# A change to a kernel

A Trainium2 kernel in raw Bass. Each change is traced through the code before it is run; then its result is given, and at the end why.

## The inputs

From the reference program:

~~~python
kernel_name = 'mk_conv_attn_hybrid_d2_conv_nchw256_r4_d4c63b'
~~~

The reference program's inputs, by name, type and shape:

~~~text
x: float32 [4, 64, 16, 16]
L0_conv_proj1_w: float32 [64, 64]
L0_conv_proj1_b: float32 [64]
L0_conv_conv0_w: float32 [64, 1, 5, 5]
L0_conv_conv0_b: float32 [64]
L0_conv_inproj_w: float32 [64, 64]
L0_conv_inproj_b: float32 [64]
L0_conv_dw_w: float32 [64, 1, 3, 3]
L0_conv_dw_b: float32 [64]
L0_conv_ln_g: float32 [64]
L0_conv_ln_b: float32 [64]
L0_conv_off_w: float32 [64, 144]
L0_conv_off_b: float32 [144]
L0_conv_mask_w: float32 [64, 72]
L0_conv_mask_b: float32 [72]
L0_conv_outproj_w: float32 [64, 64]
L0_conv_outproj_b: float32 [64]
L0_conv_conv_w: float32 [64, 64]
L0_conv_conv_b: float32 [64]
L0_conv_proj2_w: float32 [64, 64]
L0_conv_proj2_b: float32 [64]
L1_attn_att_w: float32 [192]
L1_attn_z_w: float32 [64, 128]
L1_attn_z_b: float32 [64]
L1_attn_r_w: float32 [64, 128]
L1_attn_r_b: float32 [64]
L1_attn_f_w: float32 [64, 128]
L1_attn_f_b: float32 [64]
L1_ffn_router_w: float32 [8, 64]
L1_ffn_w1: float32 [8, 64, 64]
L1_ffn_b1: float32 [8, 64]
L1_ffn_w2: float32 [8, 64, 64]
L1_ffn_b2: float32 [8, 64]
~~~

## The kernel

This version passes the check below. Parts that the changes do not touch are left out, as marked.

~~~python
from contextlib import ExitStack
import concourse.bass as bass
from concourse import mybir
ALU = mybir.AluOpType
ACT = mybir.ActivationFunctionType
AX_X = mybir.AxisListType.X
F32 = mybir.dt.float32
BF16 = mybir.dt.bfloat16
I32 = mybir.dt.int32
P = 128
B, C, H, W = 4, 64, 16, 16
BL = 2
BH = B // BL
HW = H * W
N = BL * HW
IT = HW // P
G, GC, K3 = 8, 8, 3
NPT = K3 * K3
XL = 4
XQ = W // XL
XG = XL * G
VW = XL * C
OM = 3 * G * NPT
E = 8
EP = E // 2
K5 = 5
UP, HP = W + 4, W + 2
VP = W + 4
VWX = XL + 4
ROWS = ((0, 1, 3, 2, 4), (0, 1, 3, 2, 4))
# ... lines 31 to 33 left out
AR = 3
POOLED = (3, 4)
WARM = {"projection": 8, "conv5": 2, "weights": 8, "close_l0": 2, "route": 4}
QB = 4
PARTS = 3
FIELDS = [
    ("proj1", P), ("w5", 25), ("w3", 9), ("b_proj1", 1), ("b_conv0", 1), ("b_dw", 1), ("g_ln", 1), ("b_ln", 1),
    ("eps", 1), ("one", 1), ("minus_one", 1), ("b_proj2", 1), ("b_outproj", 1), ("b_conv", 1), ("wb", 1), ("wc", 1),
    ("b_z", 1), ("b_r", 1), ("b_f", 1), ("b1", EP), ("later", 2), ("ident2", C),
    ("ident", P), ("wa", BH), ("center", P), ("mean", P),
    ("inproj", C), ("offmask", OM), ("b_row", C + OM),
# ... lines 45 to 47 left out
    ("base", 2 * NPT * XL), ("grid", W),
# ... lines 49 to 56 left out
def conv_attn_moe(nc, A_x, A_w, v_dram, out):
    ctx = ExitStack()
    with ctx:
        def sb(name, shape, dt=F32):
            return ctx.enter_context(nc.sbuf_tensor(name, shape, dt))
        def sem(name):
            return ctx.enter_context(nc.semaphore(name))
        wts = sb("wts", [P, NCOL])
        def w(name, a=0, b=None, p0=0, p1=P):
            at, width = COL[name]
            return wts[p0:p1, at + a:at + (width if b is None else b)]
        def half(bh):
            return bh * 64, bh * 64 + 64
        x_in = sb("x_in", [P, BL, HW])
        ones = sb("ones", [PARTS, P], BF16)
# ... lines 72 to 79 left out
        pick_b = sb("pick_b", [PARTS * E, EP * P], BF16)
        ident_b = sb("ident_b", [P, P], BF16)
        b_row = sb("b_row", [PARTS, C + OM], BF16)
        b_row_rest = sb("b_row_rest", [PARTS, 2, C + OM])
        b_row_part = sb("b_row_part", [PARTS, 2, C + OM], BF16)
        b2_parts = sb("b2_parts", [PARTS * E, PARTS, C], BF16)
        b2_rest = sb("b2_rest", [PARTS * E, 2, C])
# ... lines 87 to 89 left out
        h_dense = sb("h_dense", [P, BL, HW])
        b_dwc = sb("b_dwc", [P, 1])
        ln_room = sb("ln_room", [P, 4 * BL, HW])
        sq, lnv, rstd, xn = (ln_room[:, i * BL:(i + 1) * BL, :] for i in range(4))
# ... lines 94 to 100 stand in the diff
        psum_p = sb("psum_p", [P, BL, XG])
        rsum = sb("rsum", [P, BL, XG])
        hat = sb("hat", [P, BL, K3, 2, NPT * XG])
        o_abs = sb("o_abs", [P, BL, 2 * NPT * XG])
        a5_rows_sb = o_abs[:, :, 0:len(POOLED) * K5 * XG].rearrange("p b (y c) -> p b y c", y=len(POOLED))
        over_sum = sb("over_sum", [P, BL])
        far = sb("far", [1, BL], I32)
        ym = sb("ym", [P, BL, K3, NPT * XG])
        terms = sb("terms", [P, BL, K3, K3, NPT * XG])
        diag_room = terms[:, :, :, :, :].rearrange("p b x y c -> p (b x y c)")
        diag5 = diag_room[:, 0:PE5 * TILE].rearrange("p (k n) -> p k n", k=PE5)
        diag3 = diag_room[:, PE5 * TILE:(PE5 + PE3) * TILE].rearrange("p (k n) -> p k n", k=PE3)
        prod = sb("prod", [P, BL, K5, K5, VW])
# ... lines 114 to 116 left out
        samp = sb("samp", [P, BL, VW])
# ... lines 118 to 121 left out
        s_pos = sb("s_pos", [P, BL, 2, NPT * XG])
        s_hy = sb("s_hy", [P, NPT * XG])
        s_hx = sb("s_hx", [P, NPT * XG])
        s_min = sb("s_min", [P, NPT * XG])
        s_v = sb("s_v", [P, W * C])
        zeros = s_v[:, 0:B * VP * VP * C // P]
        s_term = sb("s_term", [P, VW])
# ... lines 129 to 175 left out
        NT = IT * BH
# ... lines 177 to 179 left out
        k1 = sb("k1", [P, BL, NT])
        p1 = sb("p1", [P, BL, NT, E])
# ... lines 182 to 187 left out
        both = sb("both", [P, BL, NT, E])
# ... lines 189 to 197 left out
        ps = ctx.enter_context(nc.psum_tensor("ps", [P, BL * QB, 512], F32))
        def bank(bl, i):
            return ps[:, bl * QB + i, :]
# ... lines 201 to 234 left out
        sq1_done = sem("sq1_done")
        var1_done = sem("var1_done")
        ln1_done = sem("ln1_done")
        rstd1_done = sem("rstd1_done")
# ... lines 239 to 248 stand in the diff
        psum_done = sem("psum_done")
        a5_copied = sem("a5_copied")
        pool_prod_done = sem("pool_prod_done")
        slabs_done = sem("slabs_done")
# ... lines 253 to 255 left out
        ym_done = sem("ym_done")
        terms_done = sem("terms_done")
        over_done = sem("over_done")
# ... lines 259 to 317 left out
        gelu_done = sem("gelu_done")
        spread_done = sem("spread_done")
        hcmb_done = sem("hcmb_done")
        y_done = sem("y_done")
# ... lines 322 to 328 stand in the diff
        slow_loaded = [sem(f"slow_loaded{bl}") for bl in range(BL)]
        def grid(ap):
            return ap.rearrange("p (y x) -> p y x", y=H)
        def tokens(tile, bl, bh, xl):
            p0, p1_ = half(bh)
            return tile[p0:p1_, bl, xl:HW:XL]
        def row_group(r):
            return r * TILE, r * TILE + TILE
        def tap5_out(r, t):
            o0, o1 = row_group(t)
            return ps[o0:o1, r, :].rearrange("p (b y x) -> p b y x", b=BL, y=H)
        def tap3_out(bl, r, t):
            o0, o1 = row_group(t)
            return grid(ps[o0:o1, QB * (1 - bl) + r, 0:HW])
        def tap5_banks(bl, first, last):
            return ps[:, first:last, bl * HW:(bl + 1) * HW]
        def tap3_banks(bl, first, last):
            at = QB * (1 - bl)
            return ps[:, at + first:at + last, 0:HW]
        def h_ps(bl):
            return ps[:, (QB, 0)[bl], (HW, 0)[bl]:(HW, 0)[bl] + HW]
# ... lines 350 to 356 left out
        def hid_in(bl, ep):
            at = ep % 2 * HW
            return ps[:, bl * QB:bl * QB + BH, at:at + HW]
        def expert(n):
            return n // 4 * 2 + n % 2, n // 2 % BL
        def spread_bank(n):
            return bank(n % 2, 2) if n // 2 != 2 else bank(0, n % 2)
        def slab_bank(bl, r):
            return ps[:, ((2, 3, 6, 7), (0, 1, 5, 7))[bl][r], 0:VW]
# ... lines 366 to 377 stand in the diff
            i, at = (0, first) if first < AR else (1, first - AR)
            return bank(bl, i)[:, at * K5 * XG:(at + last - first) * K5 * XG].rearrange(
                "p (y x c) -> p y x c", x=K5, c=XG)
        block = ctx.enter_context(nc.Block())
        @block.sync
        def _(sp):
            sp.dma_start(x_in[:, :, :], A_x).then_inc(x_loaded, 16)
            for i in (1, 3):
                sp.dma_start(wts[:, CUTS[i]:CUTS[i + 1]], A_w[:, CUTS[i]:CUTS[i + 1]]).then_inc(w_loaded[i], 16)
            sp.wait_ge(zeros_set, 1)
            sp.dma_start(v_dram.rearrange("b y x c -> (b y x c)").rearrange("(p n) -> p n", p=P),
                         zeros[:, :]).then_inc(v_cleared, 16)
            sp.wait_ge(v_cleared, 16)
            for bl in range(BL):
                sp.wait_ge(v_copied, bl + 1)
                for bh in range(BH):
                    p0, p1_ = half(bh)
                    inside = v_dram[BL * bh + bl, 2:2 + H, 2:2 + W, :].rearrange("y (q x) c -> y q (x c)", q=XQ)
# ... lines 396 to 407 stand in the diff
            sp.wait_ge(out_stored, 16 * BL)
        @block.gpsimd
        def _(pool):
            g = nc.gpsimd
            g.memset(upad[:, :, :, :], 0.0).then_inc(pads_zero, 1)
            g.memset(ones[:, :], 1.0).then_inc(ones_set, 1)
# ... lines 414 to 419 left out
            g.tensor_tensor(diag3[:, :, :], ident4[:, :].unsqueeze(1).broadcast_to([P, PE3, TILE]),
                            w("w3", 0, PE3).unsqueeze(2).broadcast_to([P, PE3, TILE]), ALU.mult).then_inc(diag3_set, 1)
            pool.wait_ge(center4_cleared, 1)
            blocks = center4[:, :, :].rearrange("p i c -> p (i c)")
            own = bass.AP(blocks.tensor, blocks.offset, [list(blocks.ap[0]), [C + TILE, 2], [1, TILE]])
            g.tensor_scalar(own, ident4[:, :].unsqueeze(1).broadcast_to([P, 2, TILE]), -1.0 / C, None,
# ... lines 426 to 431 stand in the diff
            left = w("b_row", p1=PARTS)
            for i in range(PARTS - 1):
                if i:
# ... lines 435 to 437 left out
                g.tensor_scalar(b_row_rest[:, i, :], b_row_part[:, i, :], w("later", i, i + 1, 0, PARTS), None,
                                ALU.mult).then_inc(b_row_step, 1)
                pool.wait_ge(b_row_step, 3 * i + 2)
                g.tensor_tensor(b_row_rest[:, i, :], b_row_rest[:, i, :], left, ALU.add).then_inc(b_row_step, 1)
                left = b_row_rest[:, i, :]
            pool.wait_ge(b_row_step, 3 * PARTS - 3)
            g.tensor_copy(b_row[:, :], left).then_inc(b_row_step, 1)
            pool.wait_ge(w_loaded[4], 16)
            g.tensor_copy(pick_b[:, :], w("pick", p1=PARTS * E)).then_inc(pick_set, 1)
            g.tensor_copy(ident_b[:, :], w("ident")).then_inc(pick_set, 1)
            left = w("b2", p1=PARTS * E)
            for i in range(PARTS):
                if i:
                    pool.wait_ge(b2_step, 2 * i)
                g.tensor_copy(b2_parts[:, i, :], left).then_inc(b2_step, 1)
                if i < PARTS - 1:
                    pool.wait_ge(b2_step, 2 * i + 1)
# ... lines 455 to 461 stand in the diff
                weights = a5_rows_sb[:, bl, dy - AR, :].rearrange("p (d x) -> p d x", d=K5)
# ... lines 463 to 469 stand in the diff
            for bl in range(BL):
                pool.wait_ge(far_set, bl + 1)
                is_far = pool.value_load(far[0:1, bl:bl + 1], min_val=0, max_val=1)
# ... lines 473 to 480 stand in the diff
                    g.tensor_tensor(points(pos), points(pos), base, ALU.add)
                    pool.drain()
                    g0 = COL["grid"][0]
                    def hats(dst, axis, coordinate):
                        at = wts[:, bass.ds(g0 + coordinate, 1)].broadcast_to([P, NPT * XG])
                        g.tensor_tensor(dst, s_pos[:, bl, axis, :], at, ALU.subtract)
                        pool.drain()
                        g.tensor_scalar(s_min[:, :], dst, 0.0, None, ALU.min)
                        pool.drain()
                        g.tensor_scalar(dst, dst, 0.0, None, ALU.max)
                        pool.drain()
                        g.tensor_tensor(dst, s_min[:, :], dst, ALU.subtract)
                        pool.drain()
                        g.tensor_scalar(dst, dst, 1.0, 0.0, ALU.add, ALU.max)
                        pool.drain()
                    with pool.Fori(0, H) as y:
                        for bh in range(BH):
                            p0, p1_ = half(bh)
                            row = v_dram[BL * bh + bl].rearrange("y x c -> y (x c)")[bass.ds(y + 2, 1),
                                                                                      2 * C:(2 + W) * C]
                            pool.dma_start(s_v[p0:p1_, :], row.broadcast_to([64, W * C])).then_inc(slow_loaded[bl], 16)
                        hats(s_hy[:, :], 1, y)
                        pool.wait_ge(slow_loaded[bl], 16 * BH * (y + 1))
                        g.tensor_tensor(s_hy[:, :], s_hy[:, :], prob[:, bl, :], ALU.mult)
                        pool.drain()
                        with pool.Fori(0, W) as x:
                            hats(s_hx[:, :], 0, x)
                            g.tensor_tensor(s_hx[:, :], s_hx[:, :], s_hy[:, :], ALU.mult)
                            pool.drain()
                            for a, b, n in ((0, 4, 4), (0, 2, 2), (0, 1, 1), (0, 8, 1)):
                                into = s_hx[:, a * XG:(a + n) * XG]
# ... lines 512 to 527 left out
            for bl in range(BL):
                pool.wait_ge(x2_done, bl + 1)
                pool.wait_ge(t2_done, bl + 1)
                g.tensor_tensor(base_out[:, bl, :], t2[:, bl, :], x2[:, bl, :], ALU.add).then_inc(base_done, 1)
        @block.scalar
        def _(act):
# ... lines 534 to 541 left out
            for bl in range(BL):
                act.wait_ge(proj1_done, bl + 1)
                a.activation(upad[:, bl, 2:2 + H, 2:2 + W], grid(bank(bl, 0)[:, 0:HW]), ACT.Gelu,
                             bias=w("b_proj1")).then_inc(u_ready, 1)
            a.preload_act_table_set(LN_EXP)
            act.wait_ge(taps5_done, 1)
            for bl in range(BL):
                a.activation(by_tap5[:, bl, 0:TG // 2, :], tap5_banks(bl, 0, TG // 2), ACT.Copy).then_inc(out5_act, 1)
# ... lines 550 to 552 left out
            a.activation(b_oc[:, :], bank(1, 2)[:, HW + P:HW + P + 1], ACT.Identity, bias=w("b_conv"))
            a.activation(b_dwc[:, :], bank(1, 2)[:, HW + P + 1:HW + P + 2], ACT.Copy)
            a.activation(router_c[:, :], bank(1, 3)[:, HW + P:HW + P + BH * E], ACT.Copy)
            a.activation(w2c[:, :], bank(1, 3)[:, HW:HW + P], ACT.Copy).then_inc(combos_copied, 1)
            for bl in range(BL):
                act.wait_ge(h_ready, bl + 1)
                a.activation(grid(h_dense[:, bl, :]), hpad[:, bl, 1:1 + H, 1:1 + W], ACT.Copy).then_inc(h_copied, 1)
            for bl in range(BL):
                act.wait_ge(taps3_done, bl + 1)
                a.activation(by_tap3[:, bl, 0:TG // 2, :], tap3_banks(bl, 0, TG // 2), ACT.Copy).then_inc(out3_act, 1)
            def square(bl, src, dst, ready, done, bias=0.0):
                act.wait_ge(ready, bl + 1)
                a.activation(dst[:, bl, :], src, ACT.Square, bias=bias).then_inc(done, 1)
            def inverse_std(bl, log, dst, ready, between, done, src=None):
                act.wait_ge(ready, bl + 1)
                a.activation(log[:, bl, :], bank(bl, 1)[:, 0:HW] if src is None else src, ACT.Ln,
                             bias=w("eps")).then_inc(between, 1)
                act.wait_ge(between, bl + 1)
                a.activation(dst[:, bl, :], log[:, bl, :], ACT.Exp, scale=-0.5).then_inc(done, 1)
# ... lines 572 to 575 left out
            a.preload_act_table(ACT.Gelu)
            for bl in range(BL):
                act.wait_ge(xn_done, bl + 1)
                a.activation(x1[:, bl, :], xn[:, bl, :], ACT.Gelu, bias=w("b_ln"),
# ... lines 580 to 610 stand in the diff
                a.activation(a5_rows_sb[:, bl, :, :].rearrange("p y c -> p (y c)"),
                             bank(bl, 1)[:, 0:len(POOLED) * K5 * XG], ACT.Copy).then_inc(a5_copied, 1)
            def copy_slabs(bl, half_):
                act.wait_ge(slabs_done, bl + 1)
                a.activation(by_slab[:, bl, 2 * half_:2 * half_ + 2, :], slab_pair(bl, half_),
                             ACT.Copy).then_inc(slabs_act, 1)
            def samples(bl):
                act.wait_ge(sT_done, bl + 1)
                a.activation(samp_t[:, bl, :].rearrange("p (q x) -> p x q", x=XL),
                             bank(bl, 3)[:, 0:HW].rearrange("p (x q) -> p x q", x=XL), ACT.Copy).then_inc(sT_copied, 1)
            def copy_tokens(bl):
                act.wait_ge(xtok_done, bl + 1)
                both_it = bank(bl, 2).rearrange("p (t c) -> p t c", t=IT)
                a.activation(a_col[:, bl, :, :], both_it[:, :, P:P + BH], ACT.Copy).then_inc(acol_copied, 1)
                a.activation(xh_tok[:, bl, :, :], both_it[:, :, 0:P], ACT.Copy).then_inc(xtok_copied, 1)
            def softmax_exp(bl):
                act.wait_ge(nbias_done, bl + 1)
                for bh in range(BH):
                    for it in range(IT):
                        a.activation(pr[:, bl, bh * IT + it, :], bank(bl, bh)[:, it * HW:(it + 1) * HW], ACT.Exp,
                                     bias=nbias[:, bl, it, bh:bh + 1],
                                     accum_out=prsum[:, bl, it, bh:bh + 1]).then_inc(exp_done, 1)
            def copy_turned(bl):
                act.wait_ge(pT_done, 2 * bl + 1)
                a.activation(prT[:, bl, 0, :], bank(bl, 0), ACT.Copy).then_inc(pT_copied_act, 1)
            def copy_att(bl):
                act.wait_ge(att_done, bl + 1)
                a.activation(att[:, bl, :], bank(bl, 2)[:, HW:2 * HW], ACT.Copy).then_inc(att_copied, 1)
            def gates(bl):
                act.wait_ge(gates_done, 2 * bl + 1)
                a.activation(rt[:, bl, :], bank(bl, 3)[:, HW:2 * HW], ACT.Tanh, bias=half_rf[:, 0:1],
                             scale=0.5).then_inc(r_done, 1)
                a.activation(zt[:, bl, :], bank(bl, 3)[:, 0:HW], ACT.Tanh, bias=w("b_z")).then_inc(z_done, 1)
# ... lines 644 to 651 stand in the diff
            copy_slabs(0, 0)
            copy_slabs(1, 0)
            samples(0)
            samples(1)
# ... lines 656 to 677 left out
            for bl in range(BL):
                act.wait_ge(gap_done, bl + 1)
                a.activation(lead[:, bl, :], gap[:, bl, :], ACT.Tanh, scale=-0.5).then_inc(lead_done, 1)
            for n in range(EP * BL):
                ep, bl = expert(n)
                act.wait_ge(hid_done, n // 2 + 1)
                a.activation(h_act[:, bl, ep, :].rearrange("p (b n) -> p b n", b=BH), hid_in(bl, ep), ACT.Gelu,
                             bias=w("b1", ep, ep + 1)).then_inc(gelu_done, 1)
        @block.vector
        def _(dve):
# ... lines 688 to 690 left out
            v.tensor_tensor(ident4[:, :], w("ident2", 0, TILE), w("ident2", TILE, C), ALU.add).then_inc(ident4_set, 1)
            dve.wait_ge(ident4_set, 1)
            v.tensor_tensor(diag5[:, :, :], ident4[:, :].unsqueeze(1).broadcast_to([P, PE5, TILE]),
                            w("w5", 0, PE5).unsqueeze(2).broadcast_to([P, PE5, TILE]), ALU.mult).then_inc(diag5_set, 1)
            def taps(bl, first, side, acc, padded, weights, bias, step):
                for n, k in enumerate(range(first, side * side)):
                    src = padded[:, bl, k // side:k // side + H, k % side:k % side + W]
                    if n == 0:
                        v.tensor_scalar(grid(acc[:, bl, :]), src, w(weights, k, k + 1), w(bias), ALU.mult,
                                        ALU.add).then_inc(step, 1)
                    else:
                        dve.wait_ge(step, bl * (side * side - first) + n)
                        v.scalar_tensor_tensor(out=grid(acc[:, bl, :]), in0=src, scalar=w(weights, k, k + 1),
                                               in1=grid(acc[:, bl, :]), op0=ALU.mult, op1=ALU.add).then_inc(step, 1)
            def add_taps(bl):
                dve.wait_ge(conv5_done, bl + 1)
                dve.wait_ge(acc5_step, (bl + 1) * (K5 * K5 - PE5))
                v.tensor_tensor(hpad[:, bl, 1:1 + H, 1:1 + W], grid(h_ps(bl)), grid(acc5[:, bl, :]),
                                ALU.add).then_inc(h_ready, 1)
            for bl in range(BL):
                dve.wait_ge(u_ready, bl + 1)
                taps(bl, PE5, K5, acc5, upad, "w5", "b_conv0", acc5_step)
# ... lines 713 to 721 left out
            def normed1(bl):
                dve.wait_ge(rstd1_done, bl + 1)
                dve.wait_ge(combos_copied, 1)
                v.scalar_tensor_tensor(out=xn[:, bl, :], in0=d1_ps(bl), scalar=b_dwc[:, 0:1], in1=rstd[:, bl, :],
                                       op0=ALU.add, op1=ALU.mult).then_inc(xn_done, 1)
            normed1(0)
            normed1(1)
            for bl in range(BL):
# ... lines 730 to 760 stand in the diff
            def inverse_sums(bl):
                dve.wait_ge(psum_done, bl + 1)
                v.reciprocal(rsum[:, bl, :], psum_p[:, bl, :]).then_inc(rsum_done, 1)
            def copy_slabs(bl, half_):
                dve.wait_ge(slabs_done, bl + 1)
# ... lines 766 to 772 stand in the diff
                v.tensor_tensor(prod[:, bl, dy, :, :].rearrange("p d (x c) -> p d x c", c=GC), win,
                                a5_rows(bl, dy, dy + 1)[:, 0].unsqueeze(3).broadcast_to([P, K5, XG, GC]),
                                ALU.mult).then_inc(prod_done, 1)
            def flags(bl):
                dve.wait_ge(over_total, bl + 1)
                v.tensor_scalar(far[:, bl:bl + 1], bank(bl, 2)[0:1, 0:1], 0.0, None, ALU.is_gt).then_inc(far_set, 1)
            def normalise(bl):
                dve.wait_ge(sum_done, bl + 1)
                dve.wait_ge(rsum_done, bl + 1)
                v.tensor_tensor(samp[:, bl, :].rearrange("p (x c) -> p x c", c=GC),
                                bank(bl, 2)[:, 0:VW].rearrange("p (x c) -> p x c", c=GC),
                                rsum[:, bl, :].unsqueeze(2).broadcast_to([P, XG, GC]), ALU.mult).then_inc(samp_done, 1)
            def gate_u(bl):
# ... lines 786 to 788 left out
                v.scalar_tensor_tensor(out=grid(zu[:, bl, :]), in0=grid(bank(bl, 2)[:, 0:HW]), scalar=b_oc[:, 0:1],
                                       in1=upad[:, bl, 2:2 + H, 2:2 + W], op0=ALU.add,
                                       op1=ALU.mult).then_inc(zu_done, 1)
            def copy_t0(bl):
                dve.wait_ge(t0_done, bl + 1)
                dve.wait_ge(xb_ready, 1)
                v.tensor_tensor(t0[:, bl, :], bank(bl, 2)[:, 0:HW], xb[:, bl, :], ALU.add).then_inc(t0_copied, 1)
            def normed2(bl):
                dve.wait_ge(rstd2_done, bl + 1)
                v.tensor_tensor(xh[:, bl, :], bank(bl, 3)[:, 0:HW], rstd2[:, bl, :], ALU.mult).then_inc(xh_done, 1)
                dve.wait_ge(xh_done, bl + 1)
                v.tensor_scalar(q[:, bl, :], xh[:, bl, :], w("wc"), w("wb"), ALU.mult, ALU.add).then_inc(q_done, 1)
            def score_max(bl):
# ... lines 802 to 807 left out
                v.tensor_tensor(a_max[:, bl, :, :], smax[:, bl, :, :], a_col[:, bl, :, :],
                                ALU.add).then_inc(amax_done, 1)
                dve.wait_ge(amax_done, bl + 1)
                v.tensor_tensor(nbias[:, bl, :, :], a_col[:, bl, :, :], a_max[:, bl, :, :],
                                ALU.subtract).then_inc(nbias_done, 1)
            def t0_xh(bl):
                dve.wait_ge(t0_copied, bl + 1)
                dve.wait_ge(xh_done, bl + 1)
                v.scalar_tensor_tensor(out=t0h[:, bl, :], in0=xh[:, bl, :], scalar=0.5, in1=t0[:, bl, :], op0=ALU.mult,
                                       op1=ALU.add).then_inc(t0h_done, 1)
            def inverse_rows(bl):
                for bh in range(BH):
# ... lines 820 to 822 left out
                    for it in range(IT):
                        v.tensor_scalar(norm[:, bl, bh * IT + it, :], w("ident"), prinv[:, bl, it, bh:bh + 1], None,
                                        ALU.mult).then_inc(norm_done, 1)
# ... lines 826 to 828 left out
            def gated(bl):
                dve.wait_ge(r_done, bl + 1)
                v.scalar_tensor_tensor(out=rx_[:, bl, :], in0=rt[:, bl, :], scalar=0.5, in1=xh[:, bl, :], op0=ALU.mult,
                                       op1=ALU.mult).then_inc(rx_done, 1)
                dve.wait_ge(rx_done, bl + 1)
                dve.wait_ge(t0h_done, bl + 1)
                v.tensor_tensor(gsum[:, bl, :], rx_[:, bl, :], t0h[:, bl, :], ALU.add).then_inc(gsum_done, 1)
                dve.wait_ge(z_done, bl + 1)
                dve.wait_ge(f_done, bl + 1)
                v.scalar_tensor_tensor(out=fz_[:, bl, :], in0=ft[:, bl, :], scalar=1.0, in1=zt[:, bl, :], op0=ALU.add,
                                       op1=ALU.mult).then_inc(fz_done, 1)
                dve.wait_ge(fz_done, bl + 1)
                dve.wait_ge(gsum_done, bl + 1)
                v.scalar_tensor_tensor(out=t2[:, bl, :], in0=fz_[:, bl, :], scalar=0.5, in1=gsum[:, bl, :],
                                       op0=ALU.mult, op1=ALU.add).then_inc(t2_done, 1)
# ... lines 844 to 859 stand in the diff
            inverse_sums(1)
            copy_slabs(1, 1)
            normalise(0)
            normalise(1)
# ... lines 864 to 895 left out
            for bl in range(BL):
                dve.wait_ge(route_step[bl], 1)
                v.tensor_tensor(rsub[:, bl, :, :], logits(bl), over_e(rmax, bl), ALU.subtract).then_inc(rsub_done, 1)
# ... lines 899 to 911 left out
            for bl in range(BL):
                normed3(bl)
                dve.wait_ge(rstd_turned, bl + 1)
                v.tensor_tensor(gap[:, bl, :], m2[:, bl, :], rstd_tok(bl), ALU.mult).then_inc(gap_done, 1)
# ... lines 916 to 923 left out
            for bl in range(BL):
                dve.wait_ge(route_step[bl], steps[0])
                v.tensor_tensor(cparts[:, bl, :, 2, :], crest[:, bl, :, :], cparts[:, bl, :, 1, :],
                                ALU.subtract).then_inc(comb_done, 1)
            for bl in range(BL):
                dve.wait_ge(combT_done, bl + 1)
                v.tensor_copy(comb_t[:, bl, :],
                              bank(bl, 2).bitcast(BF16)[0:PARTS * E, 0:BH * HW]).then_inc(combT_copied, 1)
            for n in range(EP * BL):
# ... lines 933 to 937 left out
                v.tensor_tensor(h_cmb[:, bl, ep % 2, :], h_act[:, bl, ep, :], spread_bank(n),
                                ALU.mult).then_inc(hcmb_done, 1)
            for bl in range(BL):
                dve.wait_ge(base_done, bl + 1)
                dve.wait_ge(y_done, 2 * EP - 2 + 2 * bl)
                v.tensor_tensor(res[:, bl, :], bank(bl, 3)[:, 0:HW], base_out[:, bl, :], ALU.add).then_inc(res_done, 1)
        @block.tensor
        def _(pe):
            def mm(out_, lhsT, rhs, start=True, stop=True):
                return nc.tensor.matmul(out_, lhsT, rhs, start=start, stop=stop, skip_group_check=True)
# ... lines 948 to 957 left out
            def conv5():
                for step in range(PE5 // TG):
                    for r in range(TG):
                        p0, p1_ = row_group(r)
# ... lines 962 to 974 left out
            def conv3(bl):
                pe.wait_ge(h_ready, bl + 1)
                for first in range(0, PE3, TG):
                    for r in range(TG):
                        p0, p1_ = row_group(r)
# ... lines 980 to 984 left out
            def sum_taps3(bl):
# ... lines 986 to 988 left out
                for part in range(2):
                    for bh in range(BH):
                        o0, o1 = half(bh)
# ... lines 992 to 1006 left out
            def values(bl):
                pe.wait_ge(h_copied, bl + 1)
                mm(bank(bl, 0)[:, 0:VW].rearrange("p (x c) -> p x c", c=C), ones[:, :],
                   b_row[:, 0:C].unsqueeze(1).broadcast_to([PARTS, XL, C]), True, False)
                for xl in range(XL):
                    for bh in range(BH):
                        p0, p1_ = half(bh)
# ... lines 1014 to 1030 stand in the diff
            conv5()
            combos()
            sum_taps5(0)
            sum_taps5(1)
# ... lines 1035 to 1037 left out
            conv3(1)
            sum_taps3(0)
            sum_taps3(1)
            pe.wait_ge(w_loaded[2], 16)
# ... lines 1042 to 1073 stand in the diff
                if dy in POOLED:
                    pe.wait_ge(pool_prod_done, len(POOLED) * bl + POOLED.index(dy) + 1)
                else:
                    pe.wait_ge(prod_done, (K5 - len(POOLED)) * bl + dy + 1)
                for dx in range(K5):
                    n = at * K5 + dx
                    o0, o1 = row_group(n % TG)
                    for r in groups:
                        p0, p1_ = row_group(r)
                        last = mm(slab_bank(bl, r)[o0:o1, :], ident4[p0:p1_, :], prod[p0:p1_, bl, dy, dx, :],
                                  n < TG, n >= K5 * K5 - TG)
                if at == K5 - 1:
                    last.then_inc(slabs_done, 1)
            def window_sum(bl):
# ... lines 1088 to 1090 left out
                if bl:
                    pe.wait_ge(a5_copied, BL)
                    pe.wait_ge(prod_done, K5 - len(POOLED))
# ... lines 1094 to 1099 left out
                for at in range(first, K5):
# ... lines 1101 to 1109 left out
            def to_channels(bl):
                pe.wait_ge(samp_done, bl + 1)
                pe.wait_ge(slow_done, bl + 1)
                for xl in range(XL):
                    for bh in range(BH):
                        p0, p1_ = half(bh)
# ... lines 1116 to 1127 left out
            def variance(bl, tile, ready, done):
                pe.wait_ge(ready, bl + 1)
                mm(bank(bl, 1)[:, 0:HW], w("mean"), tile[:, bl, :]).then_inc(done, 1)
            def scores(bl, it):
# ... lines 1132 to 1134 left out
                for m in range(2):
                    for bh in range(BH):
                        p0, p1_ = half(bh)
# ... lines 1138 to 1159 left out
            def attend(bl):
                pe.wait_ge(pT_copied_act, bl + 1)
                pe.wait_ge(pT_copied_dve, bl + 1)
                for jt in range(IT):
                    for bh in range(BH):
                        p0, p1_ = half(bh)
                        last = mm(bank(bl, 2)[p0:p1_, HW:2 * HW], xh_tok[:, bl, jt, p0:p1_],
# ... lines 1167 to 1180 left out
                pe.wait_ge(gsum_done, bl + 1)
                mm(bank(bl, 0)[:, 0:HW], w("center"), gsum[:, bl, :], True, False)
                pe.wait_ge(fz_done, bl + 1)
                mm(bank(bl, 0)[:, 0:HW], cenh[:, :], fz_[:, bl, :], False, True).then_inc(d3_done, 1)
# ... lines 1185 to 1193 stand in the diff
            sum_slabs(1)
            to_channels(0)
            project(0)
            to_channels(1)
# ... lines 1198 to 1230 left out
            def hidden(pair, bl):
# ... lines 1232 to 1235 left out
                for ep in (2 * pair, 2 * pair + 1):
                    for bh in range(BH):
                        p0, p1_ = half(bh)
# ... lines 1239 to 1252 left out
            def bias2(bl):
                pe.wait_ge(b2_step, 2 * PARTS - 1)
                for i in range(PARTS):
                    for bh in range(BH):
                        p0, p1_ = half(bh)
# ... lines 1258 to 1268 left out
            def second(n):
                ep, bl = expert(n)
                pe.wait_ge(hcmb_done, n + 1)
                for bh in range(BH):
                    p0, p1_ = half(bh)
# ... lines 1274 to 1306 left out
def _packed(i):
# ... lines 1308 to 1343 left out
    rows = np.arange(P)[:, None]
# ... lines 1345 to 1351 left out
    def order(off, mask):
        off = off.reshape(-1, G, NPT, 2).transpose(0, 3, 2, 1).reshape(-1, 2 * NPT * G)
# ... lines 1354 to 1356 left out
    b_row = np.concatenate([g[L0 + "inproj_b"][None], order(g[L0 + "off_b"][None], g[L0 + "mask_b"][None])], 1)
    f["b_row"] = top(np.tile(b_row, (PARTS, 1)))
# ... lines 1359 to 1363 left out
    for bh in range(BH):
# ... lines 1365 to 1383 left out
def kernel(**inputs):
# ... lines 1385 to 1395 left out
    v_dram = nc.dram_tensor("v_padded", (B, VP, VP, C), F32, kind="Internal").ap()
# ... lines 1397 to 1401 left out
~~~

## The check

Each version is built for the chip and then run in the instruction-level simulator with its race detector on. The run must end, and the outputs must be finite and agree with the reference within bounds. A version can fail by a data race, a semaphore race, a deadlock, NaN or inf, wrong values, a read of memory that it has not written, or a refusal by the build. The simulator fills memory that was never written with NaN and refuses most reads of bytes that still belong to an earlier tile. The race detector takes semaphore waits and drains, with what follows from them, as order. Queue order serves between TensorE's matmuls and transposes, except in the row-tile case below; on another engine it does not order a compute instruction's write after an earlier compute instruction's read, whatever the distance. It also counts as data races, when nothing orders them, two engines on one PSUM bank and 32-partition quadrant, reads included; two matmuls from different row tiles of one tiling mode into one bank and quadrant; and two Pool instructions in which different Q7 cores both read or both write the same 16 partitions, the cores being counted from each operand's start partition. A wait on an engine's compute instruction covers its earlier compute instructions. Most reads of SBUF or PSUM bytes last written under another tensor's name are refused, padding included.

## Change 1, to the kernel above

~~~diff
--- before.py
+++ after.py
@@ -94,7 +94,8 @@
         x1 = sb("x1", [P, BL, HW])
         v_tok = sb("v_tok", [P, BL, VW])
         v_win = sb("v_win", [P, BL, K5, VWX * C])
-        lg = sb("lg", [P, BL, NPT, XG])
+        past = sb("past", [P, BL, 2 * NPT * XG])
+        minus_ident = sb("minus_ident", [P, P])
         lmax = sb("lmax", [P, BL, XG])
         lsub = sb("lsub", [P, BL, NPT, XG])
         prob = sb("prob", [P, BL, NPT * XG])
@@ -239,10 +240,14 @@
         xn_done = sem("xn_done")
         x1_done = sem("x1_done")
         off_done = sem("off_done")
-        lg_copied = sem("lg_copied")
+        off_y_done = sem("off_y_done")
+        mask_done = sem("mask_done")
         abs_done = sem("abs_done")
         hats_y_done = sem("hats_y_done")
-        hats_done = sem("hats_done")
+        near_x_done = sem("near_x_done")
+        off_saved = sem("off_saved")
+        minus_ident_set = sem("minus_ident_set")
+        near_term_done = sem("near_term_done")
         lmax_done = sem("lmax_done")
         lsub_done = sem("lsub_done")
         prob_done = sem("prob_done")
@@ -322,7 +327,6 @@
         res_done = sem("res_done")
         out_stored = sem("out_stored")
         w_loaded = [sem(f"w_loaded{i}") for i in range(len(CUTS) - 1)]
-        near_hat = [sem(f"near_hat{bl}") for bl in range(BL)]
         route_step = [sem(f"route_step{bl}") for bl in range(BL)]
         v_stored = [sem(f"v_stored{bl}") for bl in range(BL)]
         v_windowed = [sem(f"v_windowed{bl}") for bl in range(BL)]
@@ -366,12 +370,12 @@
         def slab_pair(bl, half_):
             first, step = (((2, 1), (6, 1)), ((0, 1), (5, 2)))[bl][half_]
             return ps[:, first:first + step + 1:step, 0:VW]
-        def om_ps(bl):
-            return ps[:, bl * QB + 2:bl * QB + 4, :].rearrange("p b (k c) -> p (b k) c", k=2)
-        def off_ps(bl):
-            return om_ps(bl)[:, :, 0:2 * NPT * G].rearrange("p x (q g) -> p q x g", g=G)
+        def om_ps(bl, kind):
+            return bank(bl, (3, 2, 1)[kind])[:, 0:NPT * XG]
+        def off_ps(bl, axis):
+            return om_ps(bl, axis)
         def msk_ps(bl):
-            return om_ps(bl)[:, :, 2 * NPT * G:OM].rearrange("p x (q g) -> p q x g", g=G)
+            return om_ps(bl, 2)
         def points(ap):
             return ap.rearrange("p (q x g) -> p q x g", x=XL, g=G)
         def a5_rows(bl, first, last):
@@ -396,12 +400,12 @@
                     sp.dma_start(inside, v_tok[p0:p1_, bl, :]).then_inc(v_stored[bl], 16)
             for bl in range(BL):
                 sp.wait_ge(v_stored[bl], 16 * BH)
-                for dy in range(K5):
-                    for bh in range(BH):
-                        p0, p1_ = half(bh)
-                        rows = bass.AP(v_dram.tensor, v_dram[BL * bh + bl, dy].offset,
-                                       [[VP * C, H], [VW, XQ], [1, VWX * C]])
-                        sp.dma_start(v_win[p0:p1_, bl, dy, :], rows).then_inc(v_windowed[bl], 16)
+                for bh in range(BH):
+                    p0, p1_ = half(bh)
+                    for q_ in range(XQ):
+                        cells = bass.AP(v_dram.tensor, v_dram[BL * bh + bl, 0].offset + q_ * VW,
+                                        [[VP * C, H], [VP * C, K5], [1, VWX * C]])
+                        sp.dma_start(v_win[p0 + q_:p1_:XQ, bl, :, :], cells).then_inc(v_windowed[bl], 16)
             for bl in range(BL):
                 sp.wait_ge(res_done, bl + 1)
                 sp.dma_start(out[:, bl * HW:(bl + 1) * HW], res[:, bl, :]).then_inc(out_stored, 16)
@@ -426,6 +430,7 @@
                             ALU.add).then_inc(center4_set, 1)
             for i, name in enumerate(("b_r", "b_f")):
                 g.tensor_scalar(half_rf[:, i:i + 1], w(name), 0.5, None, ALU.mult).then_inc(half_set, 1)
+            g.tensor_scalar(minus_ident[:, :], w("ident"), -1.0, None, ALU.mult).then_inc(minus_ident_set, 1)
             g.tensor_scalar(cenh[:, :], w("center"), 0.5, None, ALU.mult).then_inc(cenh_set, 1)
             g.tensor_scalar(xb[:, :, :], x_in[:, :, :], w("b_proj2"), None, ALU.add).then_inc(xb_ready, 1)
             pool.wait_ge(w_loaded[2], 16)
@@ -455,7 +460,7 @@
                     g.tensor_tensor(b2_rest[:, i, :], left, b2_parts[:, i, :], ALU.subtract).then_inc(b2_step, 1)
                     left = b2_rest[:, i, :]
             def products(bl, dy):
-                pool.wait_ge(v_windowed[bl], 16 * BH * K5)
+                pool.wait_ge(v_windowed[bl], 16 * BH * XQ)
                 pool.wait_ge(a5_copied, bl + 1)
                 row = v_win[:, bl, dy, 0:VW]
                 win = bass.AP(row.tensor, row.offset, [list(row.ap[0]), [C, K5], [GC, XG], [1, GC]])
@@ -463,7 +468,14 @@
                 g.tensor_tensor(prod[:, bl, dy, :, :].rearrange("p d (x c) -> p d x c", c=GC), win,
                                 weights.unsqueeze(3).broadcast_to([P, K5, XG, GC]),
                                 ALU.mult).then_inc(pool_prod_done, 1)
-            pool.wait_ge(terms_done, K3 * BL)
+            def near_terms(bl):
+                pool.wait_ge(ym_done, bl + 1)
+                pool.wait_ge(near_x_done, bl + 1)
+                g.tensor_tensor(terms[:, bl, 1, :, :], ym[:, bl, :, :],
+                                hat[:, bl, 1, 0, :].unsqueeze(1).broadcast_to([P, K3, NPT * XG]),
+                                ALU.mult).then_inc(near_term_done, 1)
+            near_terms(0)
+            near_terms(1)
             for bl in range(BL):
                 for dy in POOLED:
                     products(bl, dy)
@@ -473,8 +485,7 @@
                 with pool.If(is_far > 0):
                     pool.wait_ge(samp_done, bl + 1)
                     pos = s_pos[:, bl, :, :].rearrange("p c n -> p (c n)")
-                    g.tensor_tensor(pos, hat[:, bl, 2, :, :].rearrange("p c n -> p (c n)"),
-                                    hat[:, bl, 0, :, :].rearrange("p c n -> p (c n)"), ALU.subtract)
+                    pool.wait_ge(off_saved, 2 * bl + 2)
                     g.memset(s_out[:, :], 0.0)
                     pool.drain()
                     base = w("base").rearrange("p (q x) -> p q x", x=XL).unsqueeze(3).broadcast_to([P, 2 * NPT, XL, G])
@@ -580,31 +591,34 @@
                              scale=w("g_ln")).then_inc(x1_done, 1)
             a.preload_act_table_set(LN_EXP)
             def over(bl):
-                act.wait_ge(abs_done, bl + 1)
-                a.activation(s_pos[:, bl, :, :].rearrange("p c n -> p (c n)"), o_abs[:, bl, :], ACT.Relu,
-                             bias=w("minus_one"), accum_out=over_sum[:, bl:bl + 1]).then_inc(over_done, 1)
-            def hats(bl):
+                act.wait_ge(abs_done, 2 * bl + 2)
+                a.activation(past[:, bl, :], o_abs[:, bl, :], ACT.Relu, bias=w("minus_one"),
+                             accum_out=over_sum[:, bl:bl + 1]).then_inc(over_done, 1)
+            def axis_abs(bl, axis, src):
+                a.activation(o_abs[:, bl, axis * NPT * XG:(axis + 1) * NPT * XG], src, ACT.Abs).then_inc(abs_done, 1)
+            def near_hat(bl, axis, abs_, done):
+                act.wait_ge(abs_done, abs_)
+                a.activation(hat[:, bl, 1, axis, :], o_abs[:, bl, axis * NPT * XG:(axis + 1) * NPT * XG], ACT.Identity,
+                             bias=w("one"), scale=-1.0).then_inc(done, 1)
+            def save_off(bl, axis):
+                a.activation(s_pos[:, bl, axis, :], off_ps(bl, axis), ACT.Copy).then_inc(off_saved, 1)
+            def hats_y(bl):
+                act.wait_ge(off_y_done, bl + 1)
+                axis_abs(bl, 1, off_ps(bl, 1))
+                a.activation(hat[:, bl, 2, 1, :], off_ps(bl, 1), ACT.Relu).then_inc(hats_y_done, 1)
+                a.activation(hat[:, bl, 0, 1, :], off_ps(bl, 1), ACT.Relu, scale=-1.0).then_inc(hats_y_done, 1)
+                near_hat(bl, 1, 2 * bl + 1, hats_y_done)
+            def hats_x(bl):
                 act.wait_ge(off_done, bl + 1)
-                a.activation(lg[:, bl, :, :].rearrange("p q (x g) -> p q x g", g=G), msk_ps(bl),
-                             ACT.Copy).then_inc(lg_copied, 1)
-                a.activation(points(o_abs[:, bl, :]), off_ps(bl), ACT.Abs).then_inc(abs_done, 1)
-                def far_hats(axis, done):
-                    off = off_ps(bl)[:, axis * NPT:(axis + 1) * NPT]
-                    a.activation(points(hat[:, bl, 2, axis, :]), off, ACT.Relu).then_inc(done, 1)
-                    a.activation(points(hat[:, bl, 0, axis, :]), off, ACT.Relu, scale=-1.0).then_inc(done, 1)
-                far_hats(1, hats_y_done)
-                if bl:
-                    act.wait_ge(abs_done, bl + 1)
-                    a.activation(hat[:, bl, 1, :, :].rearrange("p c n -> p (c n)"), o_abs[:, bl, :], ACT.Identity,
-                                 bias=w("one"), scale=-1.0).then_inc(near_hat[bl], 1)
-                    far_hats(0, hats_done)
-                    over(0)
-                    over(1)
+                save_off(bl, 0)
+                act.wait_ge(off_saved, 2 * bl + 1)
+                axis_abs(bl, 0, s_pos[:, bl, 0, :])
+                near_hat(bl, 0, 2 * bl + 2, near_x_done)
+                save_off(bl, 1)
+            def mask_exp(bl):
                 act.wait_ge(lsub_done, bl + 1)
                 a.activation(prob[:, bl, :], lsub[:, bl, :, :].rearrange("p q x -> p (q x)"),
                              ACT.Exp).then_inc(prob_done, 1)
-                if bl == 0:
-                    far_hats(0, hats_done)
             def copy_a5(bl):
                 act.wait_ge(over_done, bl + 1)
                 act.wait_ge(a5_done, bl + 1)
@@ -644,8 +658,14 @@
                 act.wait_ge(gates_done, 2 * bl + 2)
                 a.activation(ft[:, bl, :], bank(bl, 2)[:, 0:HW], ACT.Tanh, bias=half_rf[:, 1:2],
                              scale=0.5).then_inc(f_done, 1)
-            hats(0)
-            hats(1)
+            hats_y(0)
+            mask_exp(0)
+            hats_x(0)
+            hats_y(1)
+            hats_x(1)
+            over(0)
+            over(1)
+            mask_exp(1)
             copy_a5(0)
             copy_a5(1)
             copy_slabs(0, 1)
@@ -730,31 +750,26 @@
                 dve.wait_ge(v_done, bl + 1)
                 v.tensor_copy(v_tok[:, bl, :], bank(bl, 0)[:, 0:VW]).then_inc(v_copied, 1)
             def softmax(bl):
-                dve.wait_ge(lg_copied, bl + 1)
-                v.tensor_reduce(lmax[:, bl, :], lg[:, bl, :, :].rearrange("p q x -> p x q"), AX_X,
+                dve.wait_ge(mask_done, bl + 1)
+                v.tensor_reduce(lmax[:, bl, :], msk_ps(bl).rearrange("p (q x) -> p x q", q=NPT), AX_X,
                                 ALU.max).then_inc(lmax_done, 1)
                 dve.wait_ge(lmax_done, bl + 1)
-                v.tensor_tensor(lsub[:, bl, :, :], lg[:, bl, :, :],
+                v.tensor_tensor(lsub[:, bl, :, :], msk_ps(bl).rearrange("p (q x) -> p q x", q=NPT),
                                 lmax[:, bl, :].unsqueeze(1).broadcast_to([P, NPT, XG]),
                                 ALU.subtract).then_inc(lsub_done, 1)
-                if bl == 0:
-                    dve.wait_ge(abs_done, bl + 1)
-                    v.tensor_scalar(hat[:, bl, 1, :, :].rearrange("p c n -> p (c n)"), o_abs[:, bl, :], -1.0, 1.0,
-                                    ALU.mult, ALU.add).then_inc(near_hat[bl], 1)
             def masked_hats(bl):
-                dve.wait_ge(near_hat[bl], 1)
-                dve.wait_ge(hats_y_done, 2 * bl + 2)
+                dve.wait_ge(hats_y_done, K3 * (bl + 1))
                 dve.wait_ge(prob_done, bl + 1)
                 v.tensor_tensor(ym[:, bl, :, :], hat[:, bl, :, 1, :],
                                 prob[:, bl, :].unsqueeze(1).broadcast_to([P, K3, NPT * XG]),
                                 ALU.mult).then_inc(ym_done, 1)
-            def window_terms(bl, jx):
+            def far_terms(bl, jx):
                 dve.wait_ge(ym_done, bl + 1)
-                if jx != 1:
-                    dve.wait_ge(hats_done, 2 * bl + 2)
-                v.tensor_tensor(terms[:, bl, jx, :, :], ym[:, bl, :, :],
-                                hat[:, bl, jx, 0, :].unsqueeze(1).broadcast_to([P, K3, NPT * XG]),
-                                ALU.mult).then_inc(terms_done, 1)
+                dve.wait_ge(off_saved, 2 * bl + 1)
+                v.scalar_tensor_tensor(out=terms[:, bl, jx, :, :],
+                                       in0=off_ps(bl, 0).unsqueeze(1).broadcast_to([P, K3, NPT * XG]), scalar=0.0,
+                                       in1=ym[:, bl, :, :], op0=ALU.min if jx == 0 else ALU.max,
+                                       op1=ALU.mult).then_inc(terms_done, 1)
             def mask_sums(bl):
                 v.tensor_reduce(psum_p[:, bl, :], prob[:, bl, :].rearrange("p (q x) -> p x q", q=NPT), AX_X,
                                 ALU.add).then_inc(psum_done, 1)
@@ -766,7 +781,7 @@
                 v.tensor_copy(by_slab[:, bl, 2 * half_:2 * half_ + 2, :], slab_pair(bl, half_)).then_inc(slabs_dve, 1)
             def products(bl, dy):
                 if dy == 0:
-                    dve.wait_ge(v_windowed[bl], 16 * BH * K5)
+                    dve.wait_ge(v_windowed[bl], 16 * BH * XQ)
                     dve.wait_ge(a5_done, bl + 1)
                 row = v_win[:, bl, dy, 0:VW]
                 win = bass.AP(row.tensor, row.offset, [list(row.ap[0]), [C, K5], [GC, XG], [1, GC]])
@@ -844,16 +859,20 @@
             def normed3(bl):
                 dve.wait_ge(rstd3_done, bl + 1)
                 v.tensor_tensor(x2[:, bl, :], bank(bl, 0)[:, 0:HW], rstd3[:, bl, :], ALU.mult).then_inc(x2_done, 1)
-            for bl in range(BL):
-                softmax(bl)
-                masked_hats(bl)
-                for jx in (1, 0, 2):
-                    window_terms(bl, jx)
-            flags(0)
-            flags(1)
+            softmax(0)
+            masked_hats(0)
+            far_terms(0, 0)
+            softmax(1)
+            far_terms(0, 2)
+            masked_hats(1)
+            far_terms(1, 0)
+            far_terms(1, 2)
             for bl in range(BL):
                 for dy in range(K5 - len(POOLED)):
                     products(bl, dy)
+                    if bl and not dy:
+                        flags(0)
+                        flags(1)
             mask_sums(0)
             mask_sums(1)
             inverse_sums(0)
@@ -1014,17 +1033,24 @@
                         last = mm(bank(bl, 0)[p0:p1_, xl * C:(xl + 1) * C], tokens(h_dense, bl, bh, xl),
                                   w("inproj", p0=p0, p1=p1_), False, True)
                 last.then_inc(v_done, 1)
-            def offset_bias(bl):
-                for i in range(2):
-                    mm(om_ps(bl)[:, 2 * i:2 * i + 2, 0:OM], ones[:, :],
-                       b_row[:, C:C + OM].unsqueeze(1).broadcast_to([PARTS, 2, OM]), True, False)
+            def bias_rows(bl, kinds):
+                for kind in kinds:
+                    rows = b_row[:, C + kind * NPT * G:C + (kind + 1) * NPT * G].rearrange("p (q g) -> p q g", g=G)
+                    mm(om_ps(bl, kind).rearrange("p (q x g) -> p q x g", x=XL, g=G), ones[:, :],
+                       rows.unsqueeze(2).broadcast_to([PARTS, NPT, XL, G]), True, False)
             def offsets(bl):
                 pe.wait_ge(x1_done, bl + 1)
-                for xl in range(XL):
-                    for bh in range(BH):
-                        p0, p1_ = half(bh)
-                        last = mm(om_ps(bl)[p0:p1_, xl, 0:OM], tokens(x1, bl, bh, xl), w("offmask", p0=p0, p1=p1_),
-                                  False, True)
+                for kind in (1, 2, 0):
+                    for xl in range(XL):
+                        for bh in range(BH):
+                            p0, p1_ = half(bh)
+                            into = om_ps(bl, kind).rearrange("p (q x g) -> p q x g", x=XL, g=G)[p0:p1_, :, xl, :]
+                            last = mm(into, tokens(x1, bl, bh, xl),
+                                      w("offmask", kind * NPT * G, (kind + 1) * NPT * G, p0, p1_), False, True)
+                    if kind == 1:
+                        last.then_inc(off_y_done, 1)
+                    if kind == 2:
+                        last.then_inc(mask_done, 1)
                 last.then_inc(off_done, 1)
             pe.wait_ge(diag5_set, 1)
             pe.wait_ge(u_ready, 2)
@@ -1042,32 +1068,42 @@
             pe.wait_ge(ones_set, 1)
             pe.wait_ge(b_row_step, 3 * PARTS - 2)
             variance1(0)
-            offset_bias(0)
             variance1(1)
+            bias_rows(0, (0, 1))
+            bias_rows(1, (0, 1))
             values(0)
             values(1)
+            pe.wait_ge(xn_done, BL)
+            bias_rows(0, (2,))
             offsets(0)
-            offset_bias(1)
+            bias_rows(1, (2,))
             offsets(1)
             def window_weights(bl):
                 pe.wait_ge(v_copied, bl + 1)
                 pe.wait_ge(xn_done, BL)
-                order = (1, 0, 2)
+                pe.wait_ge(minus_ident_set, 1)
+                pe.wait_ge(lsub_done, bl + 1)
+                order = (0, 1, 2)
                 for jx in order:
-                    pe.wait_ge(terms_done, K3 * bl + order.index(jx) + 1)
+                    if jx == 1:
+                        pe.wait_ge(near_term_done, bl + 1)
+                    else:
+                        pe.wait_ge(terms_done, 2 * bl + jx // 2 + 1)
+                    unit = minus_ident[:, :] if jx == 0 else w("ident")
                     for jy in range(K3):
                         term = terms[:, bl, jx, jy, :].rearrange("p (i j c) -> p j i c", i=K3, j=K3)
                         cut = AR - jy
-                        last = mm(a5_rows(bl, jy, AR)[:, :, jx:jx + K3, :], w("ident"), term[:, 0:cut],
+                        last = mm(a5_rows(bl, jy, AR)[:, :, jx:jx + K3, :], unit, term[:, 0:cut],
                                   jx == order[0] and jy == 0, jx == order[-1] and jy == K3 - 1)
                         if jy:
-                            last = mm(a5_rows(bl, AR, AR + jy)[:, :, jx:jx + K3, :], w("ident"), term[:, cut:K3],
+                            last = mm(a5_rows(bl, AR, AR + jy)[:, :, jx:jx + K3, :], unit, term[:, cut:K3],
                                       jx == order[0] and jy == 1,
                                       jx == order[-1] and jy == K3 - 1)
                 last.then_inc(a5_done, 1)
             def flags(bl):
                 pe.wait_ge(over_done, bl + 1)
-                pe.wait_ge(hats_done, 2 * bl + 2)
+                pe.wait_ge(terms_done, 2 * bl + 2)
+                pe.wait_ge(off_saved, 2 * bl + 2)
                 mm(bank(bl, 2)[0:1, 0:1], over_sum[:, bl:bl + 1], w("one")).then_inc(over_total, 1)
             def slab_tiles(bl, at, groups):
                 dy = ROWS[bl][at]
@@ -1185,9 +1221,9 @@
             pe.wait_ge(v_copied, BL)
             keep_warm(WARM["weights"], bank(1, 0))
             window_weights(0)
+            window_weights(1)
             flags(0)
             flags(1)
-            window_weights(1)
             window_sum(0)
             window_sum(1)
             sum_slabs(0)
~~~

### Trace

1. Hunks in order.
- SBUF: `lg` goes, `past` [P,2,576] and `minus_ident` [P,P] arrive.
- Semaphores: `off_y_done`, `mask_done`, `near_x_done`, `off_saved`, `minus_ident_set`, `near_term_done` arrive; `lg_copied`, `hats_done`, `near_hat` go.
- `om_ps(bl, kind)`: x in bank 3, y in bank 2, mask in bank 1 of each half, 288 columns.
- SP: the window loads are cut by `q_` instead of by `dy`.
- Pool: `minus_ident`, `near_terms`, the new count on `v_windowed`, and `off_saved` before the far path.
- ACT: `hats_y`, `hats_x`, `mask_exp`, `save_off`, `over` into `past`.
- DVE: softmax straight from PSUM, `masked_hats`, `far_terms` from PSUM, `flags` moved.
- PE: `bias_rows`, `offsets` by kind, `window_weights` with a negated identity, `flags` waits and order.

2. Window loads. For bh=0, q_=0, the destination `v_win[0:64:4, bl, :, :]` is 16 partitions by 5 by 512, and the source is `[[VP*C,16],[VP*C,5],[1,512]]`, also 16 by 5 by 512. Partition 4y+q receives rows y+dy from column block q, which is what the old `[[VP*C,H],[VW,XQ],...]` gave. There are 2·4 DMAs per bl, each adding 16, so the full value is 128. Both consumers wait for `16 * BH * XQ` = 128, a full count. The partition step lies in dim 0, as the Trainium skill requires (DMA page).

3. Bias matmuls. `bias_rows(1, (0, 1))` writes banks 7 and 6 before any x1 wait. Could a reader of those banks be open? The printed earlier readers are the copies of the combos. `sum_taps3(0)` and `sum_taps3(1)` precede it on PE, but their waits are left out. The `d1_ps` definition is left out too. The old `offset_bias(1)` followed only `x1_done` 1, which did not cover `normed1(1)`; that suggests, without proving, that d1 is not in banks 6 and 7. No printed line shows a conflict.

4. Mask bank. Bank(bl,1) holds the variance that ACT's Ln reads. `pe.wait_ge(xn_done, BL)` precedes `bias_rows(0, (2,))`; xn needs rstd, and rstd needs the Ln. That closes the ACT read for both halves.

5. Offsets. For kind=1, xl=0, bh=0, `into` is [64,9,8] with x picked out, and the moving operand is `offmask` columns 72:144, 72 values. For kind=2 the columns are 144:216, and for kind=0 they are 0:72. The bias matmul has start=True over all 288 columns, so each token matmul adds. Each kind has its own bank, so the next bias start clears no other group's bits. `off_y_done` and `mask_done` sit on the last matmul of their kind; PE then writes another bank while ACT reads bank 2 and DVE reads bank 1.

6. Softmax, with shapes. XG = 4·8 = 32 and NPT = 9, so `msk_ps(bl)` is [128,288] in the order q, then 32. The reduction takes `rearrange("p (q x) -> p x q", q=NPT)`, [128,32,9], and reduces the last axis to `lmax` [128,32]. That is right. The subtraction then quotes the same view: `v.tensor_tensor(lsub[:, bl, :, :], msk_ps(bl).rearrange("p (q x) -> p x q", q=NPT), lmax[:, bl, :].unsqueeze(1).broadcast_to([P, NPT, XG])`. The output is [128,9,32], in1 is [128,9,32], and in0 is [128,32,9]. Before the change in0 was `lg[:, bl, :, :]`, [128,9,32].

7. Would the mismatch be harmless if only element counts mattered? Both hold 288 elements. Stream element 1 would read mask column 32 (q=1, x=0) and be stored as q=0, x=1, less lmax[1]. Element 9 would read q=0, x=1 and be stored as q=0, x=9. The logits would be scattered over cells, and `prob` with them, while the offsets stay in place. The values would be wrong on every schedule.

8. Does the builder let it through? The Trainium skill does not say. The kernel's own lines hint at a shape comparison: `grid(acc5[:, bl, :])` and `grid(h_dense[:, bl, :])` reshape contiguous operands only so that they match a 3-D partner, and `lsub[...].rearrange("p q x -> p (q x)")` is flattened to match `prob`. A mismatch of 32 by 9 against 9 by 32 would then stop the build before anything runs.

9. Remaining DVE work. `far_terms(0, 0)` waits for `off_saved` 1, which ACT posts after its only read of bank 3. It takes one PSUM tensor and one SBUF tensor, within the one-PSUM-input rule, and all its shapes are [128,3,288]. For jx=0, min(off,0)·ym is the negative of the wanted term. `minus_ident` restores the sign. For jx=2, max(off,0)·ym is right. The waits `2 * bl + jx // 2 + 1` give 1, 2, 3, 4, matching the four increments in the order (0,0), (0,2), (1,0), (1,2).

10. ACT counts. `abs_done` runs y0=1, x0=2, y1=3, x1=4. `near_hat(bl, 1, 2*bl+1)` and `near_hat(bl, 0, 2*bl+2)` fit, as does `over` at 2bl+2. `hats_y_done` rises by 3 per bl and `masked_hats` waits for 3 and 6. `off_saved` runs 1 to 4; `far_terms(1)` waits for 3, and the Pool far path waits for 2 and 4. `over` writes `past`, so `s_pos` stays intact.

11. PE window weights. `lsub_done` closes DVE's reads of bank 1, and `v_copied` closes bank 0. The starts are at jx=0, jy=0 for bank 0 and jx=0, jy=1 for bank 1, which is the first write there. Later columns find clear bits and overwrite. `flags` writes bank 2 after `off_saved` 2bl+2, behind ACT's last read.

12. Pool terms and cycles. `near_terms` waits for `ym_done` and `near_x_done`, and PE waits for `near_term_done`. `mask_exp(0)` waits for `lsub_done` 1, which needs only `mask_done`; `far_terms(0,0)` needs `hats_x(0)`, which follows `mask_exp(0)`. DVE `flags` come after `products(1,0)`, which needs `a5_done` 2, and PE runs both window weights before its `flags`. No cycle appears.

13. SBUF growth is 4608 + 512 − 2304 = 2816 bytes per partition. The total cannot be formed from the printed lines.

14. Weighing. The one certain fault is the transposed in0 of the `lsub` subtraction. It meets the builder first, where operands of [128,32,9] and [128,9,32] should be refused. If the builder compares only counts, wrong values follow instead. No race or cycle in the printed lines comes before it. The forecast is a refused build, with wrong values as the second possibility.

Verdict before the run: the build refuses it (chance of passing: 3 in 100).

### Result

The version passed the check. It also gave the right result on a Trainium2 chip.

## Why change 1 passed

A near version failed with a data race:

~~~text
PsumBankConflict: PSUM bank conflict (core 0): Activation READ(ps) and the earlier DVE READ(ps) both use PSUM bank 3, partitions 0-31, and nothing orders them: the earlier instruction is DVE instruction #24 and engine Activation is only synchronized with DVE instructions through #21.
Prior Instruction I-602 : DVE TensorReduce wait:S[off_done]>=1 out=[dt.float32@lmax_set:[[64, 128], [1, 32]]] in=[dt.float32@ps_set+1600:[[4096, 128], [1, 32], [32, 9]]] op=AluOpType.max axis=AxisListType.X  update:S[lmax_done]++1
[cut]
~~~

From that version to this one (the hunks that bear on the fault; 7 others are left out):

~~~diff
--- before.py
+++ after.py
@@ -370,13 +371,10 @@
             first, step = (((2, 1), (6, 1)), ((0, 1), (5, 2)))[bl][half_]
             return ps[:, first:first + step + 1:step, 0:VW]
-        def om_ps(bl):
-            return ps[:, bl * QB + 2:bl * QB + 4, :].rearrange("p b n -> p (b n)")[:, 0:OM * XL]
-        def om_part(bl, i):
-            k = (0, OM_CUT, OM)
-            return om_ps(bl)[:, k[i] * XL:k[i + 1] * XL].rearrange("p (q x g) -> p q x g", x=XL, g=G)
+        def om_ps(bl, kind):
+            return bank(bl, (3, 2, 1)[kind])[:, 0:NPT * XG]
         def off_ps(bl, axis):
-            return om_ps(bl)[:, axis * NPT * XG:(axis + 1) * NPT * XG]
+            return om_ps(bl, axis)
         def msk_ps(bl):
-            return om_ps(bl)[:, 2 * NPT * XG:3 * NPT * XG]
+            return om_ps(bl, 2)
         def points(ap):
             return ap.rearrange("p (q x g) -> p q x g", x=XL, g=G)
@@ -597,27 +595,29 @@
                 a.activation(past[:, bl, :], o_abs[:, bl, :], ACT.Relu, bias=w("minus_one"),
                              accum_out=over_sum[:, bl:bl + 1]).then_inc(over_done, 1)
-            def axis_abs(bl, axis):
-                a.activation(o_abs[:, bl, axis * NPT * XG:(axis + 1) * NPT * XG], off_ps(bl, axis),
-                             ACT.Abs).then_inc(abs_done, 1)
+            def axis_abs(bl, axis, src):
+                a.activation(o_abs[:, bl, axis * NPT * XG:(axis + 1) * NPT * XG], src, ACT.Abs).then_inc(abs_done, 1)
             def near_hat(bl, axis, abs_, done):
                 act.wait_ge(abs_done, abs_)
                 a.activation(hat[:, bl, 1, axis, :], o_abs[:, bl, axis * NPT * XG:(axis + 1) * NPT * XG], ACT.Identity,
                              bias=w("one"), scale=-1.0).then_inc(done, 1)
+            def save_off(bl, axis):
+                a.activation(s_pos[:, bl, axis, :], off_ps(bl, axis), ACT.Copy).then_inc(off_saved, 1)
             def hats_y(bl):
-                act.wait_ge(off_done, bl + 1)
-                axis_abs(bl, 1)
+                act.wait_ge(off_y_done, bl + 1)
+                axis_abs(bl, 1, off_ps(bl, 1))
                 a.activation(hat[:, bl, 2, 1, :], off_ps(bl, 1), ACT.Relu).then_inc(hats_y_done, 1)
                 a.activation(hat[:, bl, 0, 1, :], off_ps(bl, 1), ACT.Relu, scale=-1.0).then_inc(hats_y_done, 1)
                 near_hat(bl, 1, 2 * bl + 1, hats_y_done)
             def hats_x(bl):
-                axis_abs(bl, 0)
+                act.wait_ge(off_done, bl + 1)
+                save_off(bl, 0)
+                act.wait_ge(off_saved, 2 * bl + 1)
+                axis_abs(bl, 0, s_pos[:, bl, 0, :])
                 near_hat(bl, 0, 2 * bl + 2, near_x_done)
+                save_off(bl, 1)
             def mask_exp(bl):
                 act.wait_ge(lsub_done, bl + 1)
                 a.activation(prob[:, bl, :], lsub[:, bl, :, :].rearrange("p q x -> p (q x)"),
                              ACT.Exp).then_inc(prob_done, 1)
-            def save_off(bl):
-                a.activation(s_pos[:, bl, :, :].rearrange("p c n -> p (c n)"), om_ps(bl)[:, 0:2 * NPT * XG],
-                             ACT.Copy).then_inc(off_saved, 1)
             def copy_a5(bl):
                 act.wait_ge(over_done, bl + 1)
@@ -753,5 +751,5 @@
                 v.tensor_copy(v_tok[:, bl, :], bank(bl, 0)[:, 0:VW]).then_inc(v_copied, 1)
             def softmax(bl):
-                dve.wait_ge(off_done, bl + 1)
+                dve.wait_ge(mask_done, bl + 1)
                 v.tensor_reduce(lmax[:, bl, :], msk_ps(bl).rearrange("p (q x) -> p x q", q=NPT), AX_X,
                                 ALU.max).then_inc(lmax_done, 1)
@@ -768,4 +766,5 @@
             def far_terms(bl, jx):
                 dve.wait_ge(ym_done, bl + 1)
+                dve.wait_ge(off_saved, 2 * bl + 1)
                 v.scalar_tensor_tensor(out=terms[:, bl, jx, :, :],
                                        in0=off_ps(bl, 0).unsqueeze(1).broadcast_to([P, K3, NPT * XG]), scalar=0.0,
@@ -1035,17 +1034,22 @@
                                   w("inproj", p0=p0, p1=p1_), False, True)
                 last.then_inc(v_done, 1)
-            def offset_bias(bl):
-                for i, (k0, k1) in enumerate(((0, OM_CUT), (OM_CUT, OM))):
-                    rows = b_row[:, C + k0:C + k1].rearrange("p (q g) -> p q g", g=G)
-                    mm(om_part(bl, i), ones[:, :], rows.unsqueeze(2).broadcast_to([PARTS, (k1 - k0) // G, XL, G]),
-                       True, False)
+            def bias_rows(bl, kinds):
+                for kind in kinds:
+                    rows = b_row[:, C + kind * NPT * G:C + (kind + 1) * NPT * G].rearrange("p (q g) -> p q g", g=G)
+                    mm(om_ps(bl, kind).rearrange("p (q x g) -> p q x g", x=XL, g=G), ones[:, :],
+                       rows.unsqueeze(2).broadcast_to([PARTS, NPT, XL, G]), True, False)
             def offsets(bl):
                 pe.wait_ge(x1_done, bl + 1)
-                for xl in range(XL):
-                    for bh in range(BH):
-                        p0, p1_ = half(bh)
-                        for i, (k0, k1) in enumerate(((0, OM_CUT), (OM_CUT, OM))):
-                            last = mm(om_part(bl, i)[p0:p1_, :, xl, :], tokens(x1, bl, bh, xl),
-                                      w("offmask", k0, k1, p0, p1_), False, True)
+                for kind in (1, 2, 0):
+                    for xl in range(XL):
+                        for bh in range(BH):
+                            p0, p1_ = half(bh)
+                            into = om_ps(bl, kind).rearrange("p (q x g) -> p q x g", x=XL, g=G)[p0:p1_, :, xl, :]
+                            last = mm(into, tokens(x1, bl, bh, xl),
+                                      w("offmask", kind * NPT * G, (kind + 1) * NPT * G, p0, p1_), False, True)
+                    if kind == 1:
+                        last.then_inc(off_y_done, 1)
+                    if kind == 2:
+                        last.then_inc(mask_done, 1)
                 last.then_inc(off_done, 1)
             pe.wait_ge(diag5_set, 1)
~~~

The riskiest place is PSUM shared between ACT and DVE after the offsets matmuls. The rule is in the check's text and the PSUM page: two engines on one bank and 32-partition quadrant collide, reads included.

`bank(bl, (3, 2, 1)[kind])[:, 0:NPT * XG]` keeps it right: x in bank 3, y in 2, mask in 1 of each half. ACT alone reads y, and DVE alone reads the mask. Both read x, but ACT copies it once with `save_off(bl, 0)` and takes `axis_abs` from `s_pos`; `far_terms` waits on `off_saved` at `2 * bl + 1`. Before PE reuses the mask bank, `window_weights` waits for `lsub_done`.

The near version packed 864 columns from bank 2. The reduce at `ps_set+1600` starts at 1024 + 576, the mask in bank 3. The y block, columns 288 to 576, crossed column 512 into bank 3. ACT's and DVE's readers both waited only for `off_done`, so nothing ordered them. The ACT partner is likely a y read in `hats_y(0)`; the message names only its engine.

The trace in hindsight. Step 6 is right about the reduction and false about the subtraction. It quoted the subtraction's input as `"p (q x) -> p x q"`; that is the reduce's view. The printed subtraction has `msk_ps(bl).rearrange("p (q x) -> p q x", q=NPT)`, shape [128,9,32], equal to `lsub` and to the broadcast `lmax`. One view was assumed to serve both instructions. Comparing the two adjacent lines would have shown the difference.

Steps 7, 8 and 14 built scattered logits and a refused build on that misquotation, so both named faults are absent from the passing version.

Steps 5, 9 and 11 do touch the real risk and close it in pieces: separate banks, `off_saved` before DVE reads x, `lsub_done` before PE writes. Step 5 names ACT on bank 2 and DVE on bank 1, and step 9 notes ACT's only read of bank 3, without saying that this holds because `axis_abs` for x reads `s_pos`. No step names the rule that two engines reading one bank collide. Step 13's 2816 bytes and step 10's counts hold on recount.

To carry over. When PSUM results are repacked for ACT and DVE to read directly, list for each bank every reading engine and the wait between them, including a block that crosses column 512. Copy each operand's rearrange string from its own instruction before judging its shape.
